# A change to a kernel

A Trainium2 kernel in raw Bass. Each change is traced through the code before it is run; then its result is given, and at the end why.

## The inputs

From the reference program:

~~~python
kernel_name = 'mk_decoder_preln_d1_seqx_r8_6ef2df'
~~~

The reference program's inputs, by name, type and shape:

~~~text
x: float32 [8, 256, 128]
ctx_1024: float32 [8, 1601, 128]
mask_Bx1x1xS2_ff0: float32 [8, 1, 1, 1601]
L0_attn_Wq: float32 [128, 128]
L0_attn_Wk: float32 [128, 128]
L0_attn_Wv: float32 [128, 128]
L0_attn_Wo: float32 [128, 128]
L0_attn_rel_emb: float32 [32, 16]
L0_xattn_cq_w: float32 [128, 128]
L0_xattn_cq_b: float32 [128]
L0_xattn_ck_w: float32 [128, 128]
L0_xattn_ck_b: float32 [128]
L0_xattn_cv_w: float32 [128, 128]
L0_xattn_cv_b: float32 [128]
L0_xattn_co_w: float32 [128, 128]
L0_xattn_co_b: float32 [128]
L0_xattn_co_g: float32 [128]
L0_xattn_co_be: float32 [128]
L0_xattn_sq_w: float32 [128, 128]
L0_xattn_sq_b: float32 [128]
L0_xattn_sk_w: float32 [128, 128]
L0_xattn_sk_b: float32 [128]
L0_xattn_sv_w: float32 [128, 128]
L0_xattn_sv_b: float32 [128]
L0_xattn_so_w: float32 [128, 128]
L0_xattn_so_b: float32 [128]
L0_xattn_so_g: float32 [128]
L0_xattn_so_be: float32 [128]
L0_xattn_fi_w: float32 [128, 512]
L0_xattn_fi_b: float32 [512]
L0_xattn_fo_w: float32 [512, 128]
L0_xattn_fo_b: float32 [128]
L0_xattn_fo_g: float32 [128]
L0_xattn_fo_be: float32 [128]
L0_ffn_w_gate: float32 [128, 8]
L0_ffn_w_gate_up: float32 [8, 128, 1024]
L0_ffn_w_down: float32 [8, 512, 128]
~~~

## The kernel

This version passes the check below. Parts that the changes do not touch are left out, as marked.

~~~python
import numpy as np
import concourse.bass as bass
from concourse import mybir
from contextlib import ExitStack
F32 = mybir.dt.float32
BF16 = mybir.dt.bfloat16
U32 = mybir.dt.uint32
ALU = mybir.AluOpType
ACT = mybir.ActivationFunctionType
AX = mybir.AxisListType
B, S, D = 8, 256, 128
H, HD = 16, 8
NCTX = 1601
TOK = B * S
NT = TOK // 128
QT = S // 128
# ... lines 17 to 24 stand in the diff
E = 8
EPS = 1e-5
NBUCKET = 32
NREL = 2 * S - 1
BW = S + 128
CTX_TILES = (NCTX + 127) // 128
LAST_BATCH = B - 1
# ... lines 32 to 36 left out
def head_selector():
    sel = np.zeros((128, 2 * (HD + 1)), np.float32)
    for c in range(4):
        for r in range(HD + 1):
            sel[32 * c + r, (HD + 1) * (c % 2) + r] = 1.0
    return sel
class Build:
    def __init__(self, nc, ins, out):
        self.nc, self.ins, self.out = nc, ins, out
        self.stack = ExitStack()
        self.names = 0
        self.sems = []
    def sb(self, name, shape, dt=F32, stack=None):
        self.names += 1
        return (stack or self.stack).enter_context(self.nc.sbuf_tensor(f"{name}_{self.names}", shape, dt))
    def sem(self, name, stack):
        self.names += 1
        if not self.sems:
            stack.callback(self.clear)
        self.sems.append(self.nc.alloc_semaphore(f"{name}_{self.names}"))
        return self.sems[-1]
# ... lines 58 to 61 left out
def allocate(k):
# ... lines 63 to 66 left out
    k.XT = k.sb("XT", [128, TOK])
    k.WQK = k.sb("WQK", [128, 6, D])
    k.WVO = k.sb("WVO", [128, 6, D])
    k.FI = k.sb("FI", [128, FF])
    k.FO = k.sb("FO", [128, FT, D])
    k.ROWS = k.sb("ROWS", [128, 11, D])
    k.COLS = k.sb("COLS", [128, 12])
    k.ID = k.sb("ID", [128, 128])
    k.IDB = k.sb("IDB", [128, 128], BF16)
    k.FLIP = k.sb("FLIP", [128, 128], BF16)
    k.SEL = k.sb("SEL", [128, 2 * (HD + 1)])
# ... lines 78 to 82 left out
    k.RING = [bank[:, :] for bank in k.BANK]
    k.PO, k.PX = k.BANK[6], k.BANK[7]
    def dram(name, shape, dt):
        return nc.dram_tensor(name, shape, dt, kind="Internal")
    k.dU = dram("bias_keys", [3, H, NREL], BF16)
# ... lines 88 to 94 stand in the diff
COL = {"cq": 0, "ck": 1, "sq": 2, "sk": 3, "fi": 4}
# ... lines 96 to 101 stand in the diff
        raw = k.sb("raw", [128, 4, D], stack=st)
# ... lines 103 to 140 stand in the diff
            for dst, src in loads:
                sp.dma_start(dst, src).then_inc(loaded, 16)
# ... lines 143 to 170 stand in the diff
            nc.vector.tensor_copy(prow[0:1, 4:8, :], brow[0:1, 4:8, :]).then_inc(dve, 1)
            v.wait_ge(table, 1)
            nc.vector.tensor_copy(f[:, :], k.RING[0][0:H, 0:NREL]).then_inc(dve, 1)
            v.wait_ge(dve, 7)
            nc.vector.tensor_copy(fu[:, 0, :], f[:, :]).then_inc(dve, 1)
            v.wait_ge(dve, 8)
            nc.vector.tensor_tensor(f[:, :], f[:, :], fu[:, 0, :], ALU.subtract).then_inc(dve, 1)
# ... lines 178 to 182 left out
            nc.vector.tensor_copy(fv[:, :], k.RING[1][0:H, 0:NREL]).then_inc(dve, 1)
            v.wait_ge(w_t, 1)
            for i in range(4):
                src = k.RING[2][:, 128 * i:128 * (i + 1)]
# ... lines 187 to 192 left out
            for c in (COL["cq"], COL["sq"]):
                nc.vector.tensor_scalar(k.COLS[:, 8 + c:9 + c], k.RING[3][:, c:c + 1], SCALE, None, ALU.mult)
        @block.tensor
        def _(pe):
            pe.wait_ge(loaded, n_loads)
            for i in range(2):
# ... lines 199 to 209 stand in the diff
    nc = k.nc
    with ExitStack() as st:
        stats = k.sem("stats", st)
        meanvar = k.sem("meanvar", st)
# ... lines 214 to 218 left out
        block = st.enter_context(nc.Block())
        @block.vector
        def _(v):
            for t in range(NT):
                nc.vector.bn_stats(k.STAT[:, t, :], src[:, t, :]).then_inc(stats, 1)
            for t in range(NT):
                v.wait_ge(stats, t + 1)
                nc.vector.bn_aggr(k.MV[:, t, :], k.STAT[:, t, :]).then_inc(meanvar, 1)
            v.wait_ge(meanvar, NT)
            nc.vector.tensor_scalar(k.RSTD[:, :], k.MV[:, :, 1], EPS, None, ALU.add).then_inc(eps_added, 1)
            v.wait_ge(rstd, 1)
            for t in range(NT):
                nc.vector.tensor_scalar(dst[:, t, :], src[:, t, :], k.MV[:, t, 0:1], k.RSTD[:, t:t + 1],
                                        ALU.subtract, ALU.mult).then_inc(normed, 1)
        @block.gpsimd
        def _(pl):
            pl.wait_ge(eps_added, 1)
            nc.gpsimd.tensor_tensor(k.RSTD[:, :], k.RSTD[:, :], k.HALF[:, :], ALU.pow).then_inc(rstd, 1)
        @block.tensor
        def _(pe):
            for g in range(NT // 4):
                pe.wait_ge(normed, 4 * (g + 1))
                for j in range(4):
                    last = nc.tensor.transpose(k.RING[g][:, 128 * j:128 * (j + 1)], dst[:, 4 * g + j, :], k.ID[:, :])
                last.then_inc(turned, 1)
        @block.scalar
        def _(act):
            for g in range(NT // 4):
                act.wait_ge(turned, g + 1)
                nc.scalar.activation(k.XT[:, 512 * g:512 * (g + 1)], k.RING[g], ACT.Copy)
def split_parts(eng, ns, sem, base, parts, x):
    ns.tensor_copy(parts[0], x).then_inc(sem, 1)
    eng.wait_ge(sem, base + 1)
    ns.tensor_tensor(x, x, parts[0], ALU.subtract).then_inc(sem, 1)
    eng.wait_ge(sem, base + 2)
    ns.tensor_copy(parts[1], x).then_inc(sem, 1)
    eng.wait_ge(sem, base + 3)
    ns.tensor_tensor(parts[2], x, parts[1], ALU.subtract).then_inc(sem, 1)
# ... lines 257 to 281 stand in the diff
                    t = 4 * g + j
                    last = nc.tensor.matmul(k.RING[g][:, 128 * j:128 * (j + 1)], k.XT[:, 128 * t:128 * (t + 1)],
                                            k.WVO[:, wq, :], start=True, stop=True)
                last.then_inc(v_ready, 1)
        @block.scalar
# ... lines 287 to 304 stand in the diff
                if bv is None:
                    nc.vector.tensor_copy(k.VN[:, 4 * g:4 * g + 4, :], src)
# ... lines 307 to 344 stand in the diff
        flipped = [t[:, :, :].bitcast(BF16).rearrange("p t d -> p (t d)")[:, 0:H // 2 * BW] for t in (k.Y, k.CA)]
        loaded, turned, taken = k.sem("loaded", st), k.sem("turned", st), k.sem("taken", st)
        out = k.UQ[:, :, :].rearrange("p h c -> p (h c)")
        pieces = [(half, a) for half in range(2) for a in range(0, H // 2 * BW, 512)]
        block = st.enter_context(nc.Block())
        @block.sync
        def _(sp):
            for half in range(2):
                src = bass.AP(tensor=k.dV.ap().tensor, offset=half * H // 2 * NREL,
                              ap=[[1, 128], [NREL, H // 2], [1, BW]])
                sp.dma_start(flipped[half].rearrange("p (h c) -> p h c", h=H // 2), src).then_inc(loaded, 16)
            for a in range(3):
                src = bass.AP(tensor=k.dU.ap().tensor, offset=a * H * NREL, ap=[[1, 128], [NREL, H], [1, BW]])
                sp.dma_start(k.U[:, a, :, :], src).then_inc(loaded, 16)
            sp.wait_ge(loaded, 80)
        @block.tensor
        def _(pe):
            pe.wait_ge(loaded, 80)
            for i, (half, a) in enumerate(pieces):
                if i >= 2:
                    pe.wait_ge(taken, i - 1)
                nc.tensor.matmul(k.RING[i % 2], k.FLIP[:, :], flipped[half][:, a:a + 512], start=True, stop=True).then_inc(turned, 1)
        @block.scalar
        def _(act):
            for i, (half, a) in enumerate(pieces):
                act.wait_ge(turned, i + 1)
                o = half * (H // 2 * BW) + a
                nc.scalar.copy(out[:, o:o + 512], k.RING[i % 2]).then_inc(taken, 1)
# ... lines 373 to 376 left out
def cross_plan(p):
    T, G, LEAD = CTX_TILES, 4 * QT * 2, 3
# ... lines 379 to 394 left out
def phase_attention(k, name):
    nc = k.nc
    cross, bias = name == "C", name == "A"
    T = CTX_TILES if cross else QT
    N = NCTX if cross else S
    rows = [min(128, N - 128 * t) for t in range(T)]
    CW = (NCTX + 3) // 4
    chunks = [(c * CW, min(CW, N - c * CW)) for c in range(4)]
    grains = ([(s, qt, a, w) for s in range(2) for qt in range(QT) for a, w in chunks]
              if cross else [(s, None, 0, N) for s in range(2)])
    G = len(grains)
    NV = (T + 1) // 2
    NP = 8 if cross else 4
    GRAIN_BANKS, SCORE_BANKS, PM = (k.BANK[0:3], k.BANK[3:6], k.PX) if cross else (k.BANK[0:2], k.BANK[3:6], k.BANK[2])
# ... lines 409 to 415 stand in the diff
        PT = k.sb("PT", [128, NP, 2 * S], stack=st) if cross else k.XT[:, :].rearrange("p (r n) -> p r n", r=NP)
        OT = k.sb("OT", [128, 2, S], stack=st)
        MG = k.sb("MG", [128, 4, 4, 4], stack=st)
        MN = k.sb("MN", [128, 4, 4], stack=st)
        MP = k.sb("MP", [128, 4, 4, 3], BF16, stack=st)
# ... lines 421 to 424 left out
        if cross:
            CN = k.sb("CN", [128, T, D], stack=st)
            CT = k.sb("CT", [128, T * 128], stack=st)
            KF = k.sb("KF", [128, 2, CW], stack=st)
            KPARTS = k.sb("KPARTS", [128, 3, N], BF16, stack=st)
        def sem(n):
            return k.sem(n, st)
        m_ready, m_read = sem("m_ready"), sem("m_read")
# ... lines 433 to 438 stand in the diff
            ctx_in, ctx_turned, ctx_t_taken = sem("ctx_in"), sem("ctx_turned"), sem("ctx_t_taken")
            k_made, k_taken, k_split, k_stored = sem("k_made"), sem("k_taken"), sem("k_split"), sem("k_stored")
            v_made, v_taken = sem("v_made"), sem("v_taken")
            kp_in = [sem(f"kp_in{p}") for p in range(PAIRS)]
        block = st.enter_context(nc.Block())
        def units(b, p, per, extra=0):
            return b * (PAIRS * per) + (p * per + extra)
        def shift(b, p, by):
            return (b, p + by) if p + by < PAIRS else (b + 1, p + by - PAIRS)
        def plan(b, p, last):
            items = []
# ... lines 450 to 468 left out
        def _(pe):
# ... lines 470 to 476 left out
            def keys(p, b, a, n):
                if cross:
                    return k.KP[:, p, a:a + n]
                return k.KP[:, p, bass.ds(b * S + a, n)]
            def grain(b, p, g):
                s, qt, a, w = grains[g]
# ... lines 483 to 488 stand in the diff
                    last = nc.tensor.matmul(bank[:, 0:w], k.QP[:, p, s, bass.ds(b * S + 128 * qt, 128)],
                                            keys(p, b, a, w), start=True, stop=True)
                else:
                    for qt in range(QT):
                        last = nc.tensor.matmul(bank[:, S * qt:S * (qt + 1)],
                                                k.QP[:, p, s, bass.ds(b * S + 128 * qt, 128)],
                                                keys(p, b, 0, S), start=True, stop=True)
                last.then_inc(m_ready, 1)
            def score_tile(b, p, t):
                if t == 0:
                    pe.wait_ge(m_rows, units(b, p, 1, 1))
                slot, ago = ring_slot(p * T + t, 3, PAIRS * T)
                bank = SCORE_BANKS[slot]
                pe.wait_ge(exp_done, units(b, p, T, t - ago + 1 + EXP0))
# ... lines 503 to 510 left out
                last.then_inc(s_ready, 1)
            def values(b, p, i):
                tiles = [t for t in (2 * i, 2 * i + 1) if t < T]
                pe.wait_ge(exp_done, units(b, p, T, tiles[-1] + 1 + EXP0))
                if i == 0:
                    pe.wait_ge(o_read, units(b, p, 1, ONE))
                    pe.wait_ge(vp_ready, units(b, p, 1, 1))
# ... lines 518 to 524 left out
            def max_rows(b, p):
                pe.wait_ge(max_split, units(b, p, 4, 4 + SPLIT0))
# ... lines 527 to 531 left out
            def head_sums(b, p):
                pe.wait_ge(o_read, units(b, p, 1, 1 + ONE))
# ... lines 534 to 538 left out
            def prepare(b, what, i):
                done = b * 4 + (i + 1)
                if what == "T":
                    if i == 0:
                        pe.wait_ge(ctx_in, b * 32 + 32)
# ... lines 544 to 547 left out
                    last.then_inc(ctx_turned, 1)
# ... lines 549 to 553 left out
                    nc.tensor.matmul(k.PX[:, 0:w], k.WQK[:, WQ["C"] + 1, :], CT[:, a:a + w],
                                     start=True, stop=True).then_inc(k_made, 1)
# ... lines 556 to 580 left out
        def _(act):
# ... lines 582 to 623 left out
        def _(v):
# ... lines 625 to 658 left out
            def divide(b, p):
# ... lines 660 to 663 left out
                v.wait_ge(rec_done, units(b, p, 1, 1))
# ... lines 665 to 668 left out
            def take_values(b, i, first=False):
                v.wait_ge(v_made, b * 4 + (i + 1))
                if not first:
                    v.wait_ge(vp_ready, b * PAIRS)
# ... lines 673 to 676 left out
                last.then_inc(v_taken, 1)
# ... lines 678 to 692 left out
        def _(pl):
            pl.sem_inc(max_split, SPLIT0)
            if cross:
                pl.sem_inc(k_split, SPLIT0 - 4)
# ... lines 697 to 703 left out
            def split_maxima(b, p):
                pl.wait_ge(neg_ready, units(b, p, 1, 1))
                pl.wait_ge(m_turned, units(b, p, 1, MT0 - 3))
                x, parts = MN[:, p % 4, :], [MP[:, p % 4, :, a] for a in range(3)]
                copy(parts[0], x).then_inc(max_split, 1)
                pl.wait_ge(max_split, units(b, p, 4, 1 + SPLIT0))
                nc.gpsimd.tensor_tensor(x, x, parts[0], ALU.subtract).then_inc(max_split, 1)
                pl.wait_ge(max_split, units(b, p, 4, 2 + SPLIT0))
                copy(parts[1], x).then_inc(max_split, 1)
                pl.wait_ge(max_split, units(b, p, 4, 3 + SPLIT0))
                nc.gpsimd.tensor_tensor(parts[2], x, parts[1], ALU.subtract).then_inc(max_split, 1)
            def split_keys(b, i):
                pl.wait_ge(k_taken, b * 4 + (i + 1))
                a, w = chunks[i]
                x, parts, done = KF[:, i % 2, 0:w], [KPARTS[:, j, a:a + w] for j in range(3)], SPLIT0 - 4 + 4 * i
                copy(parts[0], x).then_inc(k_split, 1)
                pl.wait_ge(k_split, b * 16 + (done + 1))
                nc.gpsimd.tensor_tensor(x, x, parts[0], ALU.subtract).then_inc(k_split, 1)
                pl.wait_ge(k_split, b * 16 + (done + 2))
                copy(parts[1], x).then_inc(k_split, 1)
                pl.wait_ge(k_split, b * 16 + (done + 3))
                nc.gpsimd.tensor_tensor(parts[2], x, parts[1], ALU.subtract).then_inc(k_split, 1)
            def place_values(b, p):
# ... lines 727 to 729 left out
                else:
                    src = k.VN[:, bass.ds(b * QT, QT), 16 * p:16 * (p + 1)].rearrange("p t (s c) -> p t s c", s=2)
                    nc.gpsimd.tensor_copy(VP[:, p, :, :, 0:HD], src).then_inc(vp_ready, 1)
            def step(b, p, last):
                if p == PAIRS - 2 and not last:
                    if cross:
                        pl.wait_ge(v_taken, b * 4 + 8)
                    pl.wait_ge(pv_done, units(b, PAIRS - 2, NV, NV + PV0))
                    for slot in range(PAIRS - 1):
                        place_values(b + 1, slot)
                if p == PAIRS - 1 and not last:
                    pl.wait_ge(pv_done, units(b, PAIRS - 1, NV, NV + PV0))
                    place_values(b + 1, PAIRS - 1)
# ... lines 743 to 749 stand in the diff
            pl.wait_ge(vp_cleared, 2)
            for what, i in first_rounds:
                if what == "K":
                    split_keys(0, i)
            if cross:
                pl.wait_ge(v_taken, 4)
# ... lines 756 to 799 stand in the diff
        CT = k.sb("CT", [128, 2, 512], stack=st)
        GE = k.sb("GE", [128, 2, FT, 512], stack=st) if ffn else None
        HS = k.sb("HS", [128, NT, D], stack=st)
        SQ = k.sb("SQ", [128, NT], stack=st)
# ... lines 804 to 808 left out
        block = st.enter_context(nc.Block())
        @block.tensor
        def _(pe):
# ... lines 812 to 826 left out
            def project(g):
                if g >= 2:
                    pe.wait_ge(added, g - 1)
                pe.wait_ge(ca_taken, (g + 1) * (FT if ffn else 1))
# ... lines 831 to 852 left out
        def _(act):
            for g in range(NG):
                if ffn:
                    if g >= 2:
                        act.wait_ge(projected, g - 1)
                    for f in range(FT):
                        i = FT * g + f
                        act.wait_ge(ca_turned, i + 1)
                        nc.scalar.activation(GE[:, g % 2, f, :], k.RING[i % 4], ACT.Gelu,
                                             bias=k.COLS[:, COL["fi"] + f:COL["fi"] + f + 1]).then_inc(ca_taken, 1)
                else:
                    act.wait_ge(ca_turned, g + 1)
                    if g >= 2:
                        act.wait_ge(projected, g - 1)
                    nc.scalar.copy(CT[:, g % 2, :], k.RING[g % 2]).then_inc(ca_taken, 1)
            if gain is not None:
                for g in range(NG):
                    act.wait_ge(turned, g + 1)
                    nc.scalar.copy(k.XT[:, 512 * g:512 * (g + 1)], k.RING[g])
        @block.vector
        def _(v):
# ... lines 874 to 887 left out
            if gain is not None:
# ... lines 889 to 894 left out
                for g in range(NG):
                    four = slice(4 * g, 4 * g + 4)
                    for t in range(4 * g, 4 * g + 4):
                        nc.vector.tensor_scalar(HS[:, t, :], HS[:, t, :], k.MV[:, t, 0:1], k.RSTD[:, t:t + 1],
                                                ALU.subtract, ALU.mult).then_inc(normed, 1)
# ... lines 900 to 911 left out
        def _(pl):
            if gain is not None:
                pl.wait_ge(eps_added, 1)
                nc.gpsimd.tensor_tensor(k.RSTD[:, :], k.RSTD[:, :], k.HALF[:, :], ALU.pow).then_inc(rstd, 1)
def phase_experts(k):
    nc = k.nc
    CH = 4
    with ExitStack() as st:
        WG = k.sb("WG", [128, E], stack=st)
# ... lines 921 to 932 left out
        AC = k.sb("AC", [128, 2, FT, 512], stack=st)
        small_in, w_in = k.sem("small_in", st), [k.sem("w_in0", st), k.sem("w_in1", st)]
        logits, step, exp_done = k.sem("logits", st), k.sem("gate_step", st), k.sem("exp_done", st)
        g_made, u_made, silu_done, act_done = (k.sem(n, st) for n in ("g_made", "u_made", "silu_done", "act_done"))
# ... lines 937 to 948 stand in the diff
                sp.dma_start(WD[:, slot, :, :],
                             dn[bass.ds(e * FF, FF), :].rearrange("(f p) n -> p f n", p=128)).then_inc(w_in[slot], 16)
            load(0, 0)
            load(1, 1)
            with sp.Fori(0, E // 2 - 1) as i:
                for slot in range(2):
                    sp.wait_ge(down, i * (2 * CH) + CH * (slot + 1))
                    load(i * 2 + (slot + 2), slot)
            sp.wait_ge(added, E * CH + Z)
            sp.dma_start(k.out.rearrange("b (q p) d -> p (b q) d", p=128), k.X[:, :, :]).then_inc(out_done, 16)
            sp.wait_ge(out_done, 16)
        @block.tensor
        def _(pe):
            pe.wait_ge(small_in, 32)
# ... lines 963 to 966 left out
            def up(e, slot, c):
                for f in range(FT):
# ... lines 969 to 973 left out
                    nc.tensor.matmul(k.RING[2 + f % 2], WU[:, slot, FF + 128 * f:FF + 128 * (f + 1)],
                                     k.XT[:, 512 * c:512 * (c + 1)], start=True, stop=True).then_inc(u_made, 1)
            def down_products(e, slot, c):
                pe.wait_ge(act_done, e * PER + (c * FT + FT + Z))
# ... lines 978 to 995 left out
        def _(act):
            act.sem_inc(silu_done, Z)
            act.wait_ge(step, 2)
            nc.scalar.activation(LG[:, :, :], LG[:, :, :], ACT.Exp).then_inc(exp_done, 1)
            with act.Fori(0, E) as e:
                for c in range(CH):
                    for f in range(FT):
                        i = e * PER + (c * FT + f)
                        act.wait_ge(g_made, i + 1)
                        act.wait_ge(act_done, i - 3 + Z)
                        nc.scalar.activation(SI[:, f, :], k.RING[f % 2], ACT.Silu).then_inc(silu_done, 1)
        @block.vector
        def _(v):
# ... lines 1009 to 1011 left out
            def then(ins):
                n[0] += 1
                ins.then_inc(step, 1)
# ... lines 1015 to 1031 left out
            v.wait_ge(small_in, 32)
# ... lines 1033 to 1058 left out
                for c in range(CH):
                    if c + 1 < CH:
                        multiply(e, c + 1)
                    accumulate(e, c)
def program(nc, ins, out):
# ... lines 1064 to 1074 stand in the diff
                k.U = k.sb("U", [128, 3, H, BW], BF16, stack=bias)
                k.UQ = k.sb("UQ", [128, H, BW], BF16, stack=bias)
                phase_load_bias(k)
                phase_attention(k, "A")
            phase_output(k, 1, None, k.X, None, None)
            phase_norm(k, k.X, k.Y)
            phase_projections(k, "C", 8 + COL["cq"], None, None, keys=False)
            phase_attention(k, "C")
            phase_output(k, 3, ROW["co_b"], k.Y, ROW["co_g"], ROW["co_be"])
            phase_projections(k, "S", 8 + COL["sq"], COL["sk"], ROW["sv_b"], keys=True)
            phase_attention(k, "S")
            phase_output(k, 5, ROW["so_b"], k.Y, ROW["so_g"], ROW["so_be"])
# ... lines 1087 to 1110 stand in the diff
        ins[name] = nc.dram_tensor(f"in_{name}", a.shape, _mybir.dt.from_np(a.dtype), kind="ExternalInput").ap()
    out = nc.dram_tensor("out", (B, S, D), F32, kind="ExternalOutput").ap()
    program(nc, ins, out)
    r = _run(nc, [arrays], core_ids=[0])
    return r.results[0]["out"]
~~~

## The check

Each version is built for the chip and then run in the instruction-level simulator with its race detector on. The run must end, and the outputs must be finite and agree with the reference within bounds. A version can fail by a data race, a semaphore race, a deadlock, NaN or inf, wrong values, a read of memory that it has not written, or a refusal by the build. The simulator fills memory that was never written with NaN and refuses most reads of bytes that still belong to an earlier tile.

## Change 1, to the kernel above

~~~diff
--- before.py
+++ after.py
@@ -17,8 +17,10 @@
 PAIRS = H // 2
 TERMS_Q = (0, 0, 0, 1, 1, 2)
 TERMS_K = (0, 1, 2, 0, 1, 0)
-HROWS = 8 * len(TERMS_Q)
-ROW_M, ROW_MASK = 2 * HROWS, 2 * HROWS + 3
+TROWS = 2 * HD
+ROW_M, ROW_MASK = TROWS * len(TERMS_Q), TROWS * len(TERMS_Q) + 3
+K_RUNS = ((0, 3), (3 * TROWS, 2), (5 * TROWS, 1))
+ONES = float(np.array([0x3F803F80], np.uint32).view(np.float32)[0])
 SCALE = float(HD) ** -0.5
 FF = 512
 FT = FF // 128
@@ -88,7 +90,7 @@
     k.dV = dram("bias_queries", [H, NREL], BF16)
     k.dQ = [dram(f"q_parts{i}", [3, 2, HD, PAIRS, TOK], BF16) for i in range(3)]
     k.dK = [dram(f"k_parts{i}", [3, 2, HD, PAIRS, TOK], BF16) for i in range(3)]
-    k.dC = dram("ctx_k_parts", [B, 2, 3, HD, PAIRS, NCTX], BF16)
+    k.dC = dram("ctx_k_parts", [B, 3, 2, HD, PAIRS, NCTX], BF16)
     k.dMask = dram("mask_parts", [B, 3, NCTX], BF16)
 ROW = {n: i for i, n in enumerate(["cv_b", "co_b", "co_g", "co_be", "sv_b", "so_b", "so_g", "so_be",
                                    "fo_b", "fo_g", "fo_be"])}
@@ -96,6 +98,8 @@
 WQ = {"A": 0, "C": 2, "S": 4}
 def permuted(ap):
     return ap.rearrange("a (p s d) -> a s d p", p=PAIRS, s=2)
+def zeros(k, shape):
+    return bass.AP(tensor=k.ins["zeros"].tensor, offset=0, ap=[[0, n] for n in shape] + [[1, TOK // 2]])
 def phase_setup(k):
     nc, I = k.nc, k.ins
     with ExitStack() as st:
@@ -103,38 +107,30 @@
         qk = k.sb("qk", [128, 4, D], stack=st)
         brow = k.sb("brow", [1, 8, D], stack=st)
         prow = k.sb("prow", [1, 8, D], stack=st)
-        flip = k.sb("flip", [128, 128], stack=st)
+        const = k.sb("const", [128, 256 + k.SEL.shape[1]], stack=st)
         emb = k.sb("emb", [NBUCKET, H], stack=st)
         hot = k.sb("hot", [NBUCKET, 2, NREL], stack=st)
         f = k.sb("f", [H, NREL], stack=st)
         fu = k.sb("fu", [H, 3, NREL], BF16, stack=st)
         fv = k.sb("fv", [H, NREL], BF16, stack=st)
-        mask = k.sb("mask", [B, NCTX], stack=st)
-        mparts = k.sb("mparts", [B, 3, NCTX], BF16, stack=st)
         loaded = k.sem("loaded", st)
         w_t = k.sem("weights_transposed", st)
         bias_t = k.sem("bias_columns", st)
         table = k.sem("bias_table", st)
         table_read = k.sem("table_read", st)
         dve = k.sem("dve_step", st)
-        pool = k.sem("pool_step", st)
+        filled = k.sem("filled", st)
         stored = k.sem("stored", st)
-        n_loads = 0
         block = st.enter_context(nc.Block())
         loads = [(k.X[:, :, :], I["x"].rearrange("b (q p) d -> p (b q) d", p=128)),
-                 (k.ID[:, :], I["ident"]), (flip[:, :], I["flip"]), (k.SEL[:, :], I["sel"]), (emb[:, :], I["L0_attn_rel_emb"]),
-                 (hot[:, 0, :], I["hot_falling"]), (hot[:, 1, :], I["hot_rising"]),
-                 (mask[:, :], I["mask_Bx1x1xS2_ff0"].rearrange("b x y n -> (b x y) n")),
-                 (k.FI[:, :], I["L0_xattn_fi_w"]),
-                 (k.FO[:, :, :], I["L0_xattn_fo_w"].rearrange("(f p) n -> p f n", p=128))]
-        loads += [(raw[:, i, :], I[f"L0_attn_W{n}"]) for i, n in enumerate("qkvo")]
-        loads += [(qk[:, i, :], I[f"L0_xattn_{n}_w"]) for i, n in enumerate(["cq", "ck", "sq", "sk"])]
-        loads += [(k.WVO[:, i, :], I[f"L0_xattn_{n}_w"]) for i, n in ((2, "cv"), (3, "co"), (4, "sv"), (5, "so"))]
-        loads += [(brow[0:1, i, :], I[f"L0_xattn_{n}_b"].rearrange("(a n) -> a n", a=1))
-                  for i, n in enumerate(["cq", "ck", "sq", "sk"])]
-        loads += [(brow[0:1, 4:8, :], I["L0_xattn_fi_b"].rearrange("(a f n) -> a f n", a=1, f=FT))]
-        loads += [(k.ROWS[:, i, :], I[f"L0_xattn_{n}"].rearrange("(a n) -> a n", a=1).broadcast_to([128, D]))
-                  for n, i in ROW.items()]
+                 (const[:, :], I["constants"]), (raw[:, :, :], I["attention_w"].rearrange("w p n -> p w n")),
+                 (qk[:, :, :], I["qk_w"].rearrange("w p n -> p w n")),
+                 (brow[0:1, :, :], I["column_b"].unsqueeze(0)), (emb[:, :], I["rel_emb"]),
+                 (hot[:, :, :], I["hot"]),
+                 (k.WVO[:, 2:6, :], I["vo_w"].rearrange("w p n -> p w n")),
+                 (k.FI[:, :], I["fi_w"]),
+                 (k.FO[:, :, :], I["fo_w"].rearrange("(f p) n -> p f n", p=128)),
+                 (k.ROWS[:, :, :], I["row_vectors"].unsqueeze(0).broadcast_to([128, len(ROW), D]))]
         n_loads = 16 * len(loads)
         @block.sync
         def _(sp):
@@ -143,28 +139,28 @@
             sp.wait_ge(dve, 11)
             sp.dma_start(k.dU.ap().rearrange("a h n -> h a n"), fu[:, :, :]).then_inc(stored, 16)
             sp.dma_start(k.dV.ap(), fv[:, :]).then_inc(stored, 16)
-            sp.wait_ge(pool, 4)
-            sp.dma_start(k.dMask.ap(), mparts[:, :, :]).then_inc(stored, 16)
+            sp.wait_ge(filled, 3)
+            sp.dma_start(k.QP[ROW_M:ROW_M + 3, :, :, :].rearrange("r p s n -> r (p s) n").bitcast(F32),
+                         zeros(k, [3, 2 * PAIRS])).then_inc(stored, 16)
             sp.wait_ge(stored, 48)
         @block.gpsimd
         def _(pl):
-            pl.wait_ge(loaded, n_loads)
-            nc.gpsimd.tensor_copy(mparts[:, 0, :], mask[:, :]).then_inc(pool, 1)
-            pl.wait_ge(pool, 1)
-            nc.gpsimd.tensor_tensor(mask[:, :], mask[:, :], mparts[:, 0, :], ALU.subtract).then_inc(pool, 1)
-            pl.wait_ge(pool, 2)
-            nc.gpsimd.tensor_copy(mparts[:, 1, :], mask[:, :]).then_inc(pool, 1)
-            pl.wait_ge(pool, 3)
-            nc.gpsimd.tensor_tensor(mparts[:, 2, :], mask[:, :], mparts[:, 1, :], ALU.subtract).then_inc(pool, 1)
+            nc.gpsimd.memset(k.QP[96:128, :, :, :].bitcast(F32), ONES).then_inc(filled, 1)
+            nc.gpsimd.memset(k.KP[96:128, :, :].bitcast(F32), 0.0).then_inc(filled, 1)
+            pl.wait_ge(filled, 2)
+            nc.gpsimd.memset(k.KP[96:99, :, :].bitcast(F32), ONES).then_inc(filled, 1)
         @block.vector
         def _(v):
             nc.vector.memset(k.HALF[:, :], -0.5)
+            nc.vector.memset(k.QP[0:96, :, :, :].bitcast(F32), 0.0)
             v.wait_ge(loaded, n_loads)
+            nc.vector.tensor_copy(k.ID[:, :], const[:, 0:128])
+            nc.vector.tensor_copy(k.SEL[:, :], const[:, 256:])
             for i in range(4):
                 nc.vector.tensor_copy(k.WQK[:, 2 + i, :].rearrange("a (s d p) -> a s d p", s=2, d=HD),
                                       permuted(qk[:, i, :])).then_inc(dve, 1)
-            nc.vector.tensor_copy(k.FLIP[:, :], flip[:, :])
-            nc.vector.tensor_copy(k.IDB[:, :], k.ID[:, :]).then_inc(dve, 1)
+            nc.vector.tensor_copy(k.FLIP[:, :], const[:, 128:256])
+            nc.vector.tensor_copy(k.IDB[:, :], const[:, 0:128]).then_inc(dve, 1)
             for i in range(4):
                 last = nc.vector.tensor_copy(prow[0:1, i, :].rearrange("a (s d p) -> a s d p", s=2, d=HD),
                                              permuted(brow[0:1, i, :]))
@@ -199,11 +195,11 @@
                 nc.tensor.matmul(k.RING[i][0:H, 0:NREL], emb[:, :], hot[:, i, :],
                                  start=True, stop=True).then_inc(table, 1)
             for i in range(4):
-                last = nc.tensor.transpose(k.RING[2][:, 128 * i:128 * (i + 1)], raw[:, i, :], k.ID[:, :])
+                last = nc.tensor.transpose(k.RING[2][:, 128 * i:128 * (i + 1)], raw[:, i, :], const[:, 0:128])
             last.then_inc(w_t, 1)
             pe.wait_ge(dve, 6)
             for i in range(8):
-                last = nc.tensor.matmul(k.RING[3][:, i:i + 1], prow[0:1, i, :], k.ID[0:1, 0:1],
+                last = nc.tensor.matmul(k.RING[3][:, i:i + 1], prow[0:1, i, :], const[0:1, 0:1],
                                         start=True, stop=True)
             last.then_inc(bias_t, 1)
 def phase_norm(k, src, dst, then_transpose=True):
@@ -257,25 +253,26 @@
 def phase_projections(k, name, bq, bk, bv, keys):
     nc = k.nc
     wq, n = WQ[name], {"A": 0, "C": 1, "S": 2}[name]
-    items = [("q", c) for c in range(4)] + ([("k", c) for c in range(4)] if keys else [])
+    items = [(what, c) for c in range(4) for what in ("qk" if keys else "q")]
     with ExitStack() as st:
-        xf = k.sb("xf", [128, 2, 512], stack=st)
+        xf = k.sb("xf", [128, 4, 512], stack=st)
         parts = k.sb("parts", [128, 2, 3, TOK], BF16, stack=st)
+        mask = k.sb("mask", [B, NCTX], stack=st) if name == "C" else None
+        mparts = k.sb("mparts", [B, 3, NCTX], BF16, stack=st) if name == "C" else None
         projected = k.sem("projected", st)
         copied = k.sem("copied", st)
-        split = k.sem("split", st)
+        split = [k.sem("split_even", st), k.sem("split_odd", st)]
         v_ready = k.sem("v_ready", st)
-        cleared = k.sem("cleared", st)
         stored = k.sem("stored", st)
-        loaded = k.sem("loaded", st)
-        v_taken = k.sem("v_taken", st)
+        mask_in = k.sem("mask_in", st)
+        mask_split = k.sem("mask_split", st)
         block = st.enter_context(nc.Block())
         @block.tensor
         def _(pe):
             for i, (what, c) in enumerate(items):
-                if i >= 2:
-                    pe.wait_ge(copied, i - 1)
-                nc.tensor.matmul(k.RING[4 + i % 2], k.WQK[:, wq + (what == "k"), :], k.XT[:, 512 * c:512 * (c + 1)],
+                if i >= 4:
+                    pe.wait_ge(copied, i - 3)
+                nc.tensor.matmul(k.RING[4 + i % 4], k.WQK[:, wq + (what == "k"), :], k.XT[:, 512 * c:512 * (c + 1)],
                                  start=True, stop=True).then_inc(projected, 1)
             for g in range(NT // 4 if keys else 0):
                 for j in range(4):
@@ -287,18 +284,21 @@
         def _(act):
             for i, (what, c) in enumerate(items):
                 act.wait_ge(projected, i + 1)
-                if i >= 2:
-                    act.wait_ge(split, 4 * (i - 1))
+                if i >= 4:
+                    act.wait_ge(split[i % 2], 4 * (i // 2 - 1))
                 bias = (bq if what == "q" else bk)
-                nc.scalar.activation(xf[:, i % 2, :], k.RING[4 + i % 2], ACT.Identity,
+                nc.scalar.activation(xf[:, i % 4, :], k.RING[4 + i % 4], ACT.Identity,
                                      bias=k.COLS[:, bias:bias + 1] if bias is not None else 0.0,
                                      scale=SCALE if what == "q" else 1.0).then_inc(copied, 1)
+        def split_items(eng, ns, odd):
+            for i, (what, c) in enumerate(items):
+                if i % 2 == odd:
+                    eng.wait_ge(copied, i + 1)
+                    split_parts(eng, ns, split[odd], 4 * (i // 2),
+                                [parts[:, int(what == "k"), a, 512 * c:512 * (c + 1)] for a in range(3)], xf[:, i % 4, :])
         @block.vector
         def _(v):
-            for i, (what, c) in enumerate(items):
-                v.wait_ge(copied, i + 1)
-                split_parts(v, nc.vector, split, 4 * i,
-                            [parts[:, int(what == "k"), a, 512 * c:512 * (c + 1)] for a in range(3)], xf[:, i % 2, :])
+            split_items(v, nc.vector, 0)
             for g in range(NT // 4 if keys else 0):
                 v.wait_ge(v_ready, g + 1)
                 src = k.RING[g].rearrange("p (t d) -> p t d", t=4)
@@ -307,38 +307,35 @@
                 else:
                     nc.vector.tensor_tensor(k.VN[:, 4 * g:4 * g + 4, :], src,
                                             k.ROWS[:, bv:bv + 1, :].broadcast_to([128, 4, D]), ALU.add)
+            if name == "C":
+                v.wait_ge(mask_in, 16)
+                split_parts(v, nc.vector, mask_split, 0, [mparts[:, a, :] for a in range(3)], mask[:, :])
         @block.gpsimd
         def _(pl):
-            if name == "A":
-                nc.gpsimd.memset(k.QP[0:96, :, :, :], 0.0).then_inc(cleared, 1)
-                nc.gpsimd.memset(k.QP[96:128, :, :, :], 1.0).then_inc(cleared, 1)
-                pl.wait_ge(cleared, 2)
-            nc.gpsimd.memset(k.QP[96:99, :, :, :], 0.0).then_inc(cleared, 1)
-            if name != "C":
-                nc.gpsimd.memset(k.KP[96:128, :, :], 0.0).then_inc(cleared, 1)
-                pl.wait_ge(cleared, 4 if name == "A" else 2)
-                nc.gpsimd.memset(k.KP[96:99, :, :], 1.0)
+            split_items(pl, nc.gpsimd, 1)
         @block.sync
         def _(sp):
+            if name == "C":
+                sp.dma_start(mask[:, :], k.ins["mask"].rearrange("b x y n -> (b x y) n")).then_inc(mask_in, 16)
             made = 0
-            sides = [("q", k.dQ[n], k.QP)] + ([("k", k.dK[n], k.KP)] if keys else [])
-            for j, (what, dram, _) in enumerate(sides):
-                sp.wait_ge(split, 16 * (j + 1))
-                for a in range(3):
-                    sp.dma_start(dram.ap()[a].rearrange("s d p n -> (s d p) n"), parts[:, j, a, :]).then_inc(stored, 16)
-                sp.wait_ge(stored, 48 * (j + 1))
-                if what == "q" and name == "A":
-                    sp.wait_ge(cleared, 2)
-                for s in range(2):
-                    for t in range(len(TERMS_Q)):
-                        r = HROWS * s + HD * t
-                        if what == "q":
-                            dst, part = k.QP[r:r + HD, :, s, :], TERMS_Q[t]
-                        else:
-                            dst, part = k.KP[r:r + HD, :, :], TERMS_K[t]
-                        sp.dma_start(dst, dram.ap()[part, s]).then_inc(loaded, 16)
-                        made += 1
-            sp.wait_ge(loaded, 16 * made)
+            if name != "A":
+                sp.dma_start(k.QP[ROW_M:ROW_M + 3, :, :, :].rearrange("r p s n -> r (p s) n").bitcast(F32),
+                         zeros(k, [3, 2 * PAIRS])).then_inc(stored, 16)
+                made += 1
+            if name == "S":
+                sp.dma_start(k.KP[ROW_MASK:ROW_MASK + 3, :, :].bitcast(F32), zeros(k, [3, PAIRS])).then_inc(stored, 16)
+                made += 1
+            for i, (what, c) in enumerate(items):
+                sp.wait_ge(split[i % 2], 4 * (i // 2 + 1))
+                dram = (k.dQ if what == "q" else k.dK)[n].ap().rearrange("a s d p n -> (s d p) a n")
+                sp.dma_start(dram[:, :, 512 * c:512 * (c + 1)],
+                             parts[:, int(what == "k"), :, 512 * c:512 * (c + 1)]).then_inc(stored, 16)
+                made += 1
+            if name == "C":
+                sp.wait_ge(mask_split, 4)
+                sp.dma_start(k.dMask.ap(), mparts[:, :, :]).then_inc(stored, 16)
+                made += 1
+            sp.wait_ge(stored, 16 * made)
 def phase_load_bias(k):
     nc = k.nc
     with ExitStack() as st:
@@ -409,7 +406,8 @@
     NG = len(GRAIN_BANKS)
     EARLY = 3 if cross else 5
     fours = [list(range(t, min(t + 4, T))) for t in range(0, T, 4)]
-    LOADS = 7
+    LOADS = len(K_RUNS) + 1
+    QK_LOADS = 2 * len(TERMS_Q) + (0 if cross else len(K_RUNS))
     EXP0, PV0, READ0, ONE, SPLIT0, MT0 = 8, 8, 8, 1, 16, 4
     with ExitStack() as st:
         VP = k.sb("VP", [128, PAIRS, T, 2, HD + 1], stack=st)
@@ -433,6 +431,7 @@
         neg_ready, max_split, m_turned, m_rows = sem("neg_ready"), sem("max_split"), sem("m_turned"), sem("m_rows")
         s_ready, exp_done, pv_done = sem("s_ready"), sem("exp_done"), sem("pv_done")
         o_read, sums_turned, rec_done, sums_done = sem("o_read"), sem("sums_turned"), sem("rec_done"), sem("sums_done")
+        qk_in = sem("qk_in")
         vp_ready, psum_cleared, vp_cleared = sem("vp_ready"), sem("psum_cleared"), sem("vp_cleared")
         vn_cleared = sem("vn_cleared")
         if cross:
@@ -483,6 +482,8 @@
                 slot, ago = ring_slot(p * G + g, NG, PAIRS * G)
                 bank = GRAIN_BANKS[slot]
                 pe.wait_ge(m_read, units(b, p, G, g - ago + 1 + READ0))
+                if p == 0 and g == 0:
+                    pe.wait_ge(qk_in, b * (16 * QK_LOADS) + 16 * QK_LOADS)
                 if cross:
                     if g == 0:
                         pe.wait_ge(kp_in[p], b * (16 * LOADS) + 16 * LOADS)
@@ -743,7 +744,7 @@
                 for what, i, ub, up in plan(b, p, last):
                     if what == "K":
                         if i == 0:
-                            pl.wait_ge(k_stored, b * 96 + 96)
+                            pl.wait_ge(k_stored, b * 48 + 48)
                         split_keys(ub, i)
                     elif what == "neg":
                         split_maxima(ub, up)
@@ -756,44 +757,60 @@
             for slot in range(PAIRS):
                 place_values(0, slot)
             all_steps(pl, step)
-        if cross:
-            @block.sync
-            def _(sp):
-                ctx = k.ins["ctx_1024"].rearrange("b n d -> (b n) d")
-                dC = k.dC.ap().rearrange("b s a d p n -> (b s a d) p n")
-                dM = k.dMask.ap().rearrange("b a n -> (b a) n")
-                full = NCTX // 128
-                def load_context(b):
-                    sp.dma_start(CN[:, 0:full, :], ctx[bass.ds(b * NCTX, full * 128), :]
-                                 .rearrange("(t p) d -> p t d", p=128)).then_inc(ctx_in, 16)
-                    sp.dma_start(CN[0:rows[full], full, :],
-                                 ctx[bass.ds(b * NCTX + full * 128, rows[full]), :]).then_inc(ctx_in, 16)
-                def store_parts(b):
-                    sp.wait_ge(k_split, b * 16 + (16 + SPLIT0 - 4))
+        @block.sync
+        def _(sp):
+            which = {"A": 0, "C": 1, "S": 2}[name]
+            dQ, dK = (d[which].ap().rearrange("a s d p n -> (a s d) p n") for d in (k.dQ, k.dK))
+            def load_batch(b):
+                tokens = bass.ds(b * S, S)
+                if not cross:
+                    for r, parts in K_RUNS:
+                        sp.dma_start(k.KP[r:r + TROWS * parts, :, tokens],
+                                     dK[0:TROWS * parts, :, tokens]).then_inc(qk_in, 16)
+                for t, part in enumerate(TERMS_Q):
                     for s in range(2):
-                        for a in range(3):
-                            r = (s * 3 + a) * HD
-                            sp.dma_start(dC[bass.ds(b * 48 + r, HD), :, :].rearrange("d p n -> (d p) n"),
-                                         KPARTS[64 * s:64 * (s + 1), a, :]).then_inc(k_stored, 16)
-                    sp.wait_ge(k_stored, b * 96 + 96)
-                def load_keys(b, p):
-                    for s in range(2):
-                        for t, parts in ((0, 3), (3, 2), (5, 1)):
-                            r = HROWS * s + HD * t
-                            sp.dma_start(k.KP[r:r + HD * parts, p, 0:N],
-                                         dC[bass.ds(b * 48 + 24 * s, HD * parts), p, :]).then_inc(kp_in[p], 16)
-                    sp.dma_start(k.KP[ROW_MASK:ROW_MASK + 3, p, 0:N], dM[bass.ds(b * 3, 3), :]).then_inc(kp_in[p], 16)
-                load_context(0)
-                store_parts(0)
+                        r, src = TROWS * t + HD * s, TROWS * part + HD * s
+                        sp.dma_start(k.QP[r:r + HD, :, s, tokens], dQ[src:src + HD, :, tokens]).then_inc(qk_in, 16)
+            if not cross:
+                with sp.Fori(0, B) as b:
+                    load_batch(b)
+                    sp.wait_ge(qk_in, b * (16 * QK_LOADS) + 16 * QK_LOADS)
+                return
+            ctx = k.ins["ctx"].rearrange("b n d -> (b n) d")
+            dC = k.dC.ap().rearrange("b a s d p n -> (b a s d) p n")
+            dM = k.dMask.ap().rearrange("b a n -> (b a) n")
+            full = NCTX // 128
+            per_batch = 3 * TROWS
+            def load_context(b):
+                sp.dma_start(CN[:, 0:full, :], ctx[bass.ds(b * NCTX, full * 128), :]
+                             .rearrange("(t p) d -> p t d", p=128)).then_inc(ctx_in, 16)
+                sp.dma_start(CN[0:rows[full], full, :],
+                             ctx[bass.ds(b * NCTX + full * 128, rows[full]), :]).then_inc(ctx_in, 16)
+            def store_parts(b):
+                sp.wait_ge(k_split, b * 16 + (16 + SPLIT0 - 4))
+                for a in range(3):
+                    sp.dma_start(dC[bass.ds(b * per_batch + TROWS * a, TROWS), :, :].rearrange("r p n -> (r p) n"),
+                                 KPARTS[:, a, :]).then_inc(k_stored, 16)
+                sp.wait_ge(k_stored, b * 48 + 48)
+            def load_keys(b, p):
+                for r, parts in K_RUNS:
+                    sp.dma_start(k.KP[r:r + TROWS * parts, p, 0:N],
+                                 dC[bass.ds(b * per_batch, TROWS * parts), p, :]).then_inc(kp_in[p], 16)
+                sp.dma_start(k.KP[ROW_MASK:ROW_MASK + 3, p, 0:N], dM[bass.ds(b * 3, 3), :]).then_inc(kp_in[p], 16)
+            load_context(0)
+            load_batch(0)
+            store_parts(0)
+            for p in range(PAIRS):
+                load_keys(0, p)
+            with sp.Fori(0, LAST_BATCH) as b:
+                sp.wait_ge(ctx_turned, b * 4 + 4)
+                load_context(b + 1)
+                sp.wait_ge(qk_in, b * (16 * QK_LOADS) + 16 * QK_LOADS)
+                load_batch(b + 1)
+                store_parts(b + 1)
                 for p in range(PAIRS):
-                    load_keys(0, p)
-                with sp.Fori(0, LAST_BATCH) as b:
-                    sp.wait_ge(ctx_turned, b * 4 + 4)
-                    load_context(b + 1)
-                    store_parts(b + 1)
-                    for p in range(PAIRS):
-                        sp.wait_ge(s_ready, units(b, p, T, T))
-                        load_keys(b + 1, p)
+                    sp.wait_ge(s_ready, units(b, p, T, T))
+                    load_keys(b + 1, p)
 def phase_output(k, o_weight, o_bias, residual, gain, beta, ffn=False):
     nc = k.nc
     with ExitStack() as st:
@@ -937,12 +954,12 @@
         down, added, out_done = (k.sem(n, st) for n in ("down", "added", "out_done"))
         Z = 4
         block = st.enter_context(nc.Block())
-        gu = k.ins["L0_ffn_w_gate_up"].rearrange("e d f -> (e d) f")
-        dn = k.ins["L0_ffn_w_down"].rearrange("e f n -> (e f) n")
+        gu = k.ins["w_gate_up"].rearrange("e d f -> (e d) f")
+        dn = k.ins["w_down"].rearrange("e f n -> (e f) n")
         PER = CH * FT
         @block.sync
         def _(sp):
-            sp.dma_start(WG[:, :], k.ins["L0_ffn_w_gate"]).then_inc(small_in, 16)
+            sp.dma_start(WG[:, :], k.ins["w_gate"]).then_inc(small_in, 16)
             sp.dma_start(IOTA[:, :], k.ins["iota"]).then_inc(small_in, 16)
             def load(e, slot):
                 sp.dma_start(WU[:, slot, :], gu[bass.ds(e * D, D), :]).then_inc(w_in[slot], 16)
@@ -1064,11 +1081,11 @@
     k = Build(nc, ins, out)
     with k.stack:
         allocate(k)
-        phase_setup(k)
         with ExitStack() as st:
             k.VN = k.sb("VN", [128, NT, D], stack=st)
             k.KP = k.sb("KP", [128, PAIRS, TOK], BF16, stack=st)
             k.QP = k.sb("QP", [128, PAIRS, 2, TOK], BF16, stack=st)
+            phase_setup(k)
             phase_norm(k, k.X, k.Y)
             phase_projections(k, "A", None, None, None, keys=True)
             with ExitStack() as bias:
@@ -1087,24 +1104,31 @@
         phase_output(k, None, ROW["fo_b"], k.Y, ROW["fo_g"], ROW["fo_be"], ffn=True)
         phase_norm(k, k.X, k.Y)
         phase_experts(k)
-_INS = ["x", "ctx_1024", "mask_Bx1x1xS2_ff0"] + [f"L0_attn_{n}" for n in ("Wq", "Wk", "Wv", "Wo", "rel_emb")] + [
-    f"L0_xattn_{n}" for n in ("cq_w", "cq_b", "ck_w", "ck_b", "cv_w", "cv_b", "co_w", "co_b", "co_g", "co_be",
-                              "sq_w", "sq_b", "sk_w", "sk_b", "sv_w", "sv_b", "so_w", "so_b", "so_g", "so_be",
-                              "fi_w", "fi_b", "fo_w", "fo_b", "fo_g", "fo_be")] + [
-    "L0_ffn_w_gate", "L0_ffn_w_gate_up", "L0_ffn_w_down"]
 def constants():
     hot = one_hot_positions()
-    return {"ident": np.eye(128, dtype=np.float32), "flip": np.ascontiguousarray(np.eye(128, dtype=np.float32)[::-1]), "sel": head_selector(),
-            "hot_falling": np.ascontiguousarray(hot[:, ::-1]), "hot_rising": hot,
+    eye = np.eye(128, dtype=np.float32)
+    return {"constants": np.concatenate([eye, eye[::-1], head_selector()], axis=1),
+            "hot": np.stack([hot[:, ::-1], hot], axis=1), "zeros": np.zeros(TOK // 2, np.float32),
             "iota": np.ascontiguousarray(np.broadcast_to(np.arange(E, dtype=np.float32), (128, E)))}
+def layout(v):
+    def stack(names):
+        return np.stack([v[f"L0_{n}"] for n in names])
+    return {"x": v["x"], "ctx": v["ctx_1024"], "mask": v["mask_Bx1x1xS2_ff0"], "rel_emb": v["L0_attn_rel_emb"],
+            "attention_w": stack(["attn_Wq", "attn_Wk", "attn_Wv", "attn_Wo"]),
+            "qk_w": stack([f"xattn_{n}_w" for n in ("cq", "ck", "sq", "sk")]),
+            "vo_w": stack([f"xattn_{n}_w" for n in ("cv", "co", "sv", "so")]),
+            "column_b": np.concatenate([stack([f"xattn_{n}_b" for n in ("cq", "ck", "sq", "sk")]),
+                                        v["L0_xattn_fi_b"].reshape(FT, D)]),
+            "row_vectors": stack([f"xattn_{n}" for n in ROW]),
+            "fi_w": v["L0_xattn_fi_w"], "fo_w": v["L0_xattn_fo_w"], "w_gate": v["L0_ffn_w_gate"],
+            "w_gate_up": v["L0_ffn_w_gate_up"], "w_down": v["L0_ffn_w_down"]}
 def kernel(**inputs):
     import numpy as _np
     import concourse.bacc as _bacc
     from concourse import mybir as _mybir
     from concourse.bass_utils import run_bass_kernel_spmd as _run
     nc = _bacc.Bacc("TRN2", target_bir_lowering=False, num_devices=1)
-    data = {n: _np.ascontiguousarray(inputs[n]) for n in _INS}
-    data.update(constants())
+    data = {n: _np.ascontiguousarray(a) for n, a in {**layout(inputs), **constants()}.items()}
     arrays, ins = {}, {}
     for name, a in data.items():
         arrays[f"in_{name}"] = a
~~~

### Trace

1. Hunks in order.
 - Constants: `HROWS` goes; `TROWS = 16`, `ROW_M = 96`, `ROW_MASK = 99`, `K_RUNS`, `ONES`.
 - `dC` becomes `[B, 3, 2, HD, PAIRS, NCTX]`.
 - `zeros` is a stride-0 DRAM source.
 - Setup: packed loads, `const`, mask work removed, memsets of QP and KP, semaphore `filled`, one zero DMA.
 - PE in setup reads `const` instead of `k.ID`.
 - Projections: interleaved `items`, four `xf` slots, banks 4 to 7, `split` as two semaphores, Pool taking odd items, mask split, one store per item.
 - Attention: `LOADS`, `QK_LOADS`, `qk_in`, `k_stored` at 48 per batch, a sync program for every name.
 - Experts, program and host: input names, setup moved inside the QP/KP stack, `layout`.

2. Row mapping. `r, src = TROWS * t + HD * s, TROWS * part + HD * s` puts the terms at rows 0 to 95. For t=3, s=1: QP rows 56..63 come from dQ rows 24..31, which is part 1, s 1. Keys: run (0,3) fills rows 0..47 with parts 0,1,2; run (48,2) fills 48..79 with parts 0,1; run (80,1) fills 80..95 with part 0. That equals `TERMS_K = (0,1,2,0,1,0)`. KP holds both s halves, so QP for side s must be zero on the other side's rows. `memset(k.QP[0:96, ...].bitcast(F32), 0.0)` supplies that, and every later write to rows 0..95 with a given s goes to the same rows in A, C and S. The zeros survive all three phases.

3. Constant rows, phase by phase. Setup sets QP 96..127 to bf16 ones (0x3F80 twice per word, exact as an fp32 value), KP 96..127 to zero, then KP 96..98 to ones after `pl.wait_ge(filled, 2)`. The two increments that meet 2 are the first two memsets. The DMA that zeros QP 96..98 waits `filled` 3, the total, so the QP memset has finished. Phase C zeros the m rows by DMA and loads the mask into KP 99..101. Phase S zeros the m rows and `k.KP[ROW_MASK:ROW_MASK + 3]`. KP ones at 96..98 are not touched by `load_keys`, which writes 0..95 and 99..101. QP 99..127 times KP zeros gives zero. Nothing is stale.

4. Shapes of the zero DMAs. QP[96:99] as `r (p s) n` in fp32 is [3,16,1024]; the source is [[0,3],[0,16],[1,1024]] over 1024 floats. KP[99:102] is [3,8,1024] against `zeros(k, [3, PAIRS])`. Both match. The repeated side is the source, and the Trainium skill permits a source to repeat; only a repeated destination is unsafe.

5. Setup data. `n_loads` is 16*11 = 176. `const` is 128+128+18 = 274 columns, as the concatenation gives. `column_b` is [8,128] with cq, ck, sq, sk, then fi. `hot` index 0 is falling. `row_vectors` follows the order of `ROW`. PE waits `loaded` before reading `const`, so the new ID copy on Vector is off its path. `dve` still counts 4 WQK, 1 IDB, 1 prow, so `wait_ge(dve, 6)` and 7 hold; the new copies do not increment. `stored` at 48 is dU, dV and the zero DMA.

6. Space. VN+KP+QP are 8192+32768+65536 = 106496 bytes, now under setup with about 24 KB of its own; that is small. Projections C holds xf 8192, parts 24576, mask 6404, mparts 9606 = 48778. Attention C, which runs on the same base, already holds VP 7488, PT 16384, OT 2048, CN 6656, CT 6656, KF 3208, KPARTS 9606 = 52046. The new peak is lower than that one.

7. Could the four-deep ring in projections be overrun? With keys, items 0..7 are q0,k0,q1,k1 and so on. PE at i=4 waits `copied` 1 (item 0), at i=7 waits 4 (item 3); banks 4+i%4 are 4..7, while V uses 0..3. ACT at i=4 waits `split[0]` 4, item 0; at i=5 waits `split[1]` 4, item 1; at i=7 waits `split[1]` 8, item 3. Vector and Pool each use base 4*(i//2): 0,4,8,12 on their own semaphore. Every wait is met by one engine's increments. Name C has four q items: even c on Vector, odd on Pool, no reuse. Pool operands are all SBUF, so its lack of PSUM access does not matter.

8. Stores. `(s d p) a n` gives [128,3,2048], sliced to [128,3,512], equal to the `parts` slice. The wait is `4 * (i // 2 + 1)`, the item's last subtraction. `made`: A 8; C 1+4+1 = 6; S 2+8 = 10; the final wait is 16*made. The mask split waits `mask_in` 16, and dMask waits `mask_split` 4. dMask is read only in attention C, later. The DRAM parts are complete before attention reads them.

9. QP/KP loading in attention. In A and S, 12+3 = 15 loads give 240 per batch. Sync waits b*240+240 before the next batch, so two batches never share the count in flight: batch 0 to 240, batch 3 to 960, batch 7 to 1920. PE waits the same value at `p == 0 and g == 0`. Could a read for batch b come earlier on PE? `score_tile` needs `m_rows`, which depends on that batch's grains; the plan is left out, but `shift` only goes forward in p, making (b+1, 0) grain 0 the first of its batch. Column ranges `bass.ds(b * S, S)` are disjoint between batches, so a load ahead overwrites nothing that is being read. Rows 96..98 written by the maxima are outside the loads.

10. Is a deadlock possible in cross? Sync issues context 0 and batch 0 (192) before `store_parts(0)`, so the first grain's `qk_in` wait needs nothing from PE. In the loop, b*192+192 waits only for DMAs already issued, then `load_batch(b + 1)`. PE's lookahead grain for b+1 needs 192 more, issued before the `s_ready` waits. No cycle arises.

11. dC counts. Three stores of [128,N] per batch: rows b*48+16a, flattened (r p), match partition order (s d p). `k_stored` reaches b*48+48 on both sync and Pool. `load_keys` issues 3+1 = 4 = `LOADS`, so `kp_in` steps by 64. Batches occupy separate dC rows.

12. New operand forms: a DMA whose SBUF destination has a register-held free offset, with `bass.ds` on both sides. The partition comes from dim 0 and later dims stay inside the row, as the Trainium skill requires. It names no ban on a dynamic SBUF offset. Widening bitcasts cover contiguous, even-length rows.

13. Weighing. No count, row or shape disagrees. The riskiest new access is PE's read of QP and KP while sync loads them, closed by `pe.wait_ge(qk_in, b * (16 * QK_LOADS) + 16 * QK_LOADS)`. What remains is the unseen plan order and whether the builder accepts the dynamic destinations. The forecast is that the version passes.

Verdict before the run: it passes the check (chance of passing: 84 in 100).

### Result

The version passed the check.

## Why change 1 passed

A near version failed with a semaphore race:

~~~text
SemaphoreRace: PE (I-566) waits for semaphore $113 qk_in_84 >= 240, which can be met by SP (I-2567) (incremented it to 16), SP (I-2574) (incremented it to 32), SP (I-2581) (incremented it to 48), SP (I-2584) (incremented it to 64), SP (I-2595) (incremented it to 80), SP (I-2602) (incremented it to 96), SP (I-2609) (incremented it to 112), SP (I-2616) (incremented it to 128), SP (I-2623) (incremented it to 144), SP (I-2634) (incremented it to 160), SP (I-2645) (incremented it to 176), SP (I-2652) (incremented it to 192), SP (I-2659) (incremented it to 208), SP (I-2666) (incremented it to 224), SP (I-2677) (incremented it to 240) and also by SP (I-2584) (incremented it to 64), SP (I-2595) (inc [cut]
~~~

From that version to this one:

~~~diff
--- before.py
+++ after.py
@@ -775,4 +775,5 @@
                 with sp.Fori(0, B) as b:
                     load_batch(b)
+                    sp.wait_ge(qk_in, b * (16 * QK_LOADS) + 16 * QK_LOADS)
                 return
             ctx = k.ins["ctx"].rearrange("b n d -> (b n) d")
@@ -805,4 +806,5 @@
                 sp.wait_ge(ctx_turned, b * 4 + 4)
                 load_context(b + 1)
+                sp.wait_ge(qk_in, b * (16 * QK_LOADS) + 16 * QK_LOADS)
                 load_batch(b + 1)
                 store_parts(b + 1)
~~~

The place where the near version broke is `qk_in`, one semaphore shared by every batch's loads. In A and S a batch issues 12 + 3 = 15 DMAs, and PE waits for `b * (16 * QK_LOADS) + 16 * QK_LOADS`, which is 240 at b = 0.

The Trainium skill's DMA page states the rule. DMAs finish independently, and with two in flight on one semaphore a later one's increments can fill the count before an earlier one has landed.

Here `sp.wait_ge(qk_in, ...)` follows `load_batch(b)` with the same value. The loads of batch 1 are therefore issued only once batch 0 stands at its full 240, and no foreign increment can meet PE's wait.

The near version lacked that line. Its message says PE's wait for `qk_in_84 >= 240` can be met by one set of fifteen SP increments and also by another. The printed part shows the second set starting at SP (I-2584) and is then cut, so increments from the next trip of the `Fori` are the likely substitutes.

The value 240 points to the form without cross, the first hunk. The cross form has 12 loads, 192 per batch. The second hunk places the same wait before `load_batch(b + 1)`; its absence alone was not run. Neither added wait can deadlock, since each waits only for DMAs that SP has already issued.

The trace in hindsight. The forecast was right. Step 9 decided it: sync waits b*240+240 before the next batch, "so two batches never share the count in flight"; step 10 gives the 192 of the cross form. Step 13 is incomplete where it says the access is "closed by `pe.wait_ge(qk_in, b * (16 * QK_LOADS) + 16 * QK_LOADS)`": the diff between the versions leaves that PE wait alone, and it raced; that wait together with the SP wait of the same value closes it. The byte counts of step 6, 48778 against 52046, hold. Steps 9 and 10 rest partly on the left-out plan order. The pass settles that the builder accepts the dynamic SBUF destinations of step 12, and nothing about the chip.

To carry over. When a loop issues several DMAs per trip on one semaphore and another engine waits for each trip's total, check that the issuing engine waits for that total, or for something that follows the other engine's wait, before it issues the next trip's DMAs. The consumer's wait alone does not separate the trips.
